# A change to a kernel

A Trainium2 kernel in raw Bass for eight cores. Each change is traced through the code before it is run; then its result is given, and at the end why.

## The inputs

From the reference program:

~~~python
kernel_name = 'mk_recurrent_d1_jaxref_1024_2bf1dd'
~~~

The reference program's inputs, by name, type and shape, before any split over the cores:

~~~text
L0_attn_u: float32 [8, 4096, 1024]
L0_attn_in_proj_w: float32 [4240, 1024]
L0_attn_conv_w: float32 [2176, 4]
L0_attn_conv_b: float32 [2176]
L0_attn_conv_w_bw: float32 [2176, 4]
L0_attn_conv_b_bw: float32 [2176]
L0_attn_dt_bias: float32 [16]
L0_attn_dt_bias_bw: float32 [16]
L0_attn_A_log: float32 [16]
L0_attn_A_b_log: float32 [16]
L0_attn_D: float32 [16]
L0_attn_D_b: float32 [16]
L0_attn_norm_w: float32 [2048]
L0_attn_out_proj_w: float32 [1024, 2048]
L0_ffn_weight: float32 [1024, 1024]
L0_ffn_bias: float32 [1024]
~~~

## The kernel

This version passes the check below. Parts that the changes do not touch are left out, as marked.

~~~python
import numpy as np
import ml_dtypes
from contextlib import ExitStack
import concourse.bass as bass
import concourse.mybir as mybir
from concourse.bass_utils import run_bass_kernel_spmd
F32 = mybir.dt.float32
BF16 = mybir.dt.bfloat16
FP8 = mybir.dt.float8e4
I32 = mybir.dt.int32
AF = mybir.ActivationFunctionType
ALU = mybir.AluOpType
BF = ml_dtypes.bfloat16
D = 1024
L = 4096
DIN = 2048
NH = 16
G = 256
NG = L // G
Q = 128
NC = L // Q
NEG = -1.0e30
EPS = 1e-5
TINY = 1e-30
ENGINES = ("pe", "act", "dve", "pool", "sp")
class Unit:
    def __init__(self, eng, steps, after, us, land, table, slot, turn, rank):
        self.eng, self.steps, self.after = eng, steps, after
        self.us, self.land, self.table, self.slot = us, land, table, slot
        self.turn, self.rank = turn, rank
        self.value = 0
        self.waits = []
        self.seen = {}
def flat(tokens):
    for t in tokens:
        if t is None:
            continue
        if isinstance(t, (list, tuple)):
            yield from flat(t)
        else:
            yield t
class Plan:
    def __init__(self):
        self.units = []
        self.turn = 0
        self.rank = None
    def put(self, eng, steps, after, us, table=None):
        if not isinstance(steps, list):
            steps = [steps]
        rank = self.turn if self.rank is None else self.rank
        land = 0.25 if eng == "pe" else 0.12
        self.units.append(Unit(eng, steps, sorted(set(flat(after))), us, land, table, None,
                               self.turn, rank))
        return len(self.units) - 1
    def dma(self, eng, slot, step, after, kb, us=0.5, rate=180.0, lat=None):
        land = lat or 2.0 + kb / rate
        rank = self.turn if self.rank is None else self.rank
        self.units.append(Unit(eng, [step], sorted(set(flat(after))), us, land, None, slot,
                               self.turn, rank))
        return len(self.units) - 1
# ... lines 61 to 84 left out
        done = self.done = [0.0] * n
        start = self.start = [0.0] * n
        know = {e: {} for e in ENGINES}
        count = self.count = {}
        free = dict.fromkeys(ENGINES, 0.0)
        can = {e: [] for e in ENGINES}
        table = None
        phase = sorted(u.turn for u in self.units if u.table)
        order = {e: [] for e in ENGINES}
        for i, u in enumerate(self.units):
            if not left[i]:
                can[u.eng].append((i, 0.0))
        for _ in range(n):
            best = None
            for e in ENGINES:
                ready = can[e]
                if e == "act":
                    ready = [x for x in ready if not self.units[x[0]].table
                             or self.units[x[0]].turn <= phase[0]]
                if ready:
                    at = max(free[e], min(t for _, t in ready))
                    if best is None or at < best[0]:
                        best = (at, e, ready)
            at, e, ready = best
            now = [x for x in ready if x[1] <= at]
            def rank(x):
                return self.units[x[0]].rank, x[0]
            pick = min(now, key=rank)
            can[e].remove(pick)
            i = pick[0]
            u = self.units[i]
            cost = u.us
            self.settle(i, know[e], count)
            cost += (0.1 if e == "pe" else 0.06) * len(u.waits)
            if u.table is not None and u.table != table:
                cost += 1.3
                table = u.table
            start[i] = at
            free[e] = at + cost
            done[i] = at + cost + u.land
            order[e].append(i)
            if e == "act" and u.table:
                phase.remove(u.turn)
            for j in nexts[i]:
                left[j] -= 1
                if not left[j]:
                    can[self.units[j].eng].append((j, max(done[t] for t in self.units[j].after)))
        return order
    def emit(self, eng, handle, sems, queue):
        units = [self.units[i] for i in queue]
        early = [[] for _ in units]
        if eng == "pe":
            for n in range(1, len(units)):
                if len(units[n - 1].steps) > 4:
                    early[n - 1] = [w for w in units[n].waits if w[2] < units[n - 1].value]
        for n, u in enumerate(units):
            for w in u.waits:
                if not n or w not in early[n - 1]:
                    handle.wait_ge(sems[w[0]], w[1])
            for k, step in enumerate(u.steps):
                if k == len(u.steps) - (4 if u.us < 1.2 else 2):
                    for w in early[n]:
                        handle.wait_ge(sems[w[0]], w[1])
                last = step(handle)
            last.then_inc(sems[u.slot or u.eng], 16 if u.slot else 1)
class Ring:
    def __init__(self, name, bufs):
        self.name, self.bufs = name, bufs
        self.free = [[] for _ in bufs]
        self.n = 0
    def take(self):
        i = self.n % len(self.bufs)
        self.n += 1
        return i, self.bufs[i], self.free[i]
    def give(self, i, tokens):
        self.free[i] = list(flat([tokens]))
    def all_free(self):
        return list(flat(self.free))
def pe_us(cols):
    return cols / 2300.0
def act_us(n):
    return 0.18 + n * 0.00083
def dve1(n):
    return 0.16 + n * 0.00104
def dve2(n):
    return 0.16 + n * 0.00052
def dve4(n):
    return 0.16 + n * 0.00027
def pool_us(n):
    return 0.3 + n * 0.0027
def build_consts():
    c = {}
    c["c_i128"] = np.eye(128, dtype=BF)
    tt = np.arange(128)[None, :] - np.arange(128)[:, None]
    mfw = np.where(tt < 0, NEG, 0.0).astype(np.float32)
    mbw = np.where(tt > 0, NEG, 0.0).astype(np.float32)
    tri = (tt >= 0).astype(np.float32)
    c["c_tri"] = np.stack([tri, np.ascontiguousarray(tri.T)])
    c["c_onesf"] = np.ones((128, 128), np.float32)
    rh = np.zeros((2, 128, NH, 128), dtype=BF)
    for i in range(3):
        for h in range(NH):
            rh[:, i * 16 + h, h, :] = 1.0
    for d, m in enumerate((mfw, mbw)):
        rh[d, 57 - d] = NEG
        rh[d, 64:128] = np.tile(m[0:64, 0:64], (1, 2))[:, None, :]
    c["c_rh"] = rh.reshape(2, 128, NH * 128)
    lt = np.zeros((128, 2, 2, 128), dtype=BF)
    lt[57, :, 0, 64:128] = 1.0
    lt[56, :, 1, 0:64] = 1.0
    for b in range(2):
        lt[64:128, :, b, b * 64:(b + 1) * 64] = np.eye(64, dtype=BF)[:, None, :]
    c["c_lt"] = lt
    spl = np.zeros((128, 2, 2, 64), dtype=BF)
    spl[:, 0, 0, 48:51] = 1.0
    spl[:, 1, 0, 52:55] = 1.0
    c["c_spl"] = spl
    c["c_ii"] = np.tile(np.eye(64, dtype=BF), (2, 1))
    on = np.zeros((128, 128), dtype=BF)
    on[0:3, :] = 1.0
    c["c_on3"] = on
    return c
def record(nc, dr, A, PS):
    P = Plan()
    put, dma = P.put, P.dma
    ar = A("ar", [128, 8 * 2320 + 8 * 2048], BF16)
    WX = 0
    WZ = 8 * 2320
    cd = A("cd", [128, 72, 64], BF16)
    ii = A("ii", [128, 64], BF16)
    i128 = A("i128", [128, 128], BF16)
    tri = A("tri", [128, 128], F32)
    onesf = A("onesf", [128, 128], F32)
    on3 = A("on3", [128, 128], BF16)
    ddiag = A("ddiag", [128, NH, 128], BF16)
    dvt = A("dvt", [128, NH], F32)
    cwt = A("cwt", [128, 72], F32)
    cbt = A("cbt", [128, 18], F32)
    dbt = A("dbt", [128, 32], F32)
    nega = A("nega", [128, 32], F32)
    nwt = A("nwt", [128, 16], F32)
    cst = A("cst", [128, 4], F32)
    stats = A("stats", [128, NC, 4], F32)
    dtall = A("dtall", [128, NC, NH], F32)
    ub = [A(f"u{i}", [128, D], F32) for i in range(2)]
    bns = A("bns", [128, 2, 12], F32)
    xn = A("xn", [128, D], BF16)
    xt = [A(f"xt{i}", [128, 8, G], BF16) for i in range(2)]
    stg = [A(f"stg{i}", [128, 4, 264], BF16) for i in range(5)]
    sbc = [A(f"sbc{i}", [128, 1, 264], BF16) for i in range(2)]
    cvx = [A(f"cvx{i}", [128, 4, G], BF16) for i in range(2)]
    cvb = [A(f"cvb{i}", [128, 2, G], BF16) for i in range(2)]
    xtm = [A(f"xtm{i}", [128, NH, 2, 128], BF16) for i in range(2)]
    btm = [A(f"btm{i}", [128, 2, 128], BF16) for i in range(2)]
    szb = [A(f"sz{i}", [128, DIN], BF16) for i in range(2)]
    eb = [A(f"e{i}", [128, 1024], BF16) for i in range(3)]
    gcb = [A("gc", [128, 1024], BF16)]
    gb = [A("g", [128, 2, 1024], BF16)]
    bwb = [A(f"bw{i}", [128, 1024], BF16) for i in range(2)]
    stt = [A(f"st{i}", [128, 1024], BF16) for i in range(2)]
    stmp = A("stmp", [128, 1024], F32)
    yzb = [A(f"yz{i}", [128, DIN], BF16) for i in range(3)]
    sq = A("sq", [128, 1024], BF16)
    rhb = [A("rh", [128, DIN], BF16)]
    lts = [A(f"lts{i}", [128, 2, 2, 128], BF16) for i in range(2)]
    ltt = [A("ltt", [128, 2, 128], BF16)]
    spl = [A("spl", [128, 2, 2, 64], BF16)]
    cbm = [A(f"cbm{i}", [128, G], BF16) for i in range(2)]
    dec = [A(f"dec{i}", [128, 8], F32) for i in range(2)]
    sm = [A(f"sm{i}", [128, 10, 32], F32) for i in range(2)]
    wb = [A(f"w{i}", [128, 32], BF16) for i in range(2)]
    rr = [A(f"rr{i}", [128, 5], F32) for i in range(2)]
    qs = [A("qs", [128, 3, 32], F32)]
    v8 = A("v8", [128, D], FP8)
    ost = [A("ost", [128, 512], F32)]
    fbs = A("fbs", [128, 8], F32)
    fbh = A("fbh", [128, 3, 8], BF16)
    xd2 = A("xd2", [128, DIN], BF16)
    xdn = xd2[:, 0:D]
    xdt = [xd2[:, D:DIN].rearrange("p (k t) -> p k t", k=8)]
    ps = PS("ps", [128, 4096], F32)
    WF = 0
    yt_o = 8192
    yb_o = yt_o + 2 * 2048
    fb_o = yb_o + 2048
    gf_o = fb_o + 1024
    WO = WZ
    PJ = Ring("pj", [ps[:, 0:512], ps[:, 512:1024]])
    CV = Ring("cv", [ps[:, 1024:2048]])
    SC = Ring("sc", [ps[:, 2048:3072], ps[:, 3072:4096]])
    U = Ring("u", ub)
    XT = Ring("xt", xt)
    STG = Ring("stg", stg)
    SBC = Ring("sbc", sbc)
    CVX = Ring("cvx", cvx)
    CVB = Ring("cvb", cvb)
    XTM = Ring("xtm", xtm)
    BTM = Ring("btm", btm)
    SZ = Ring("sz", szb)
    E = Ring("e", eb)
    GC = Ring("gc", gcb)
    GB = Ring("g", gb)
    BW = Ring("bw", bwb)
    ST = Ring("st", stt)
    YZ = Ring("yz", yzb[:2])
    UM = Ring("um", [yzb[2][:].bitcast(F32)])
    RH = Ring("rh", rhb)
    LTT = Ring("ltt", ltt)
    LTS = Ring("lts", lts)
    SPL = Ring("spl", spl)
    CBM = Ring("cbm", cbm)
    DEC = Ring("dec", dec)
    SMS = Ring("sms", sm)
    W = Ring("w", wb)
    RR = Ring("rr", rr)
    QS = Ring("qs", qs)
    XDN = Ring("xdn", [xdn])
    XDT = Ring("xdt", xdt)
    XN = Ring("xn", [xn])
    SQ = Ring("sq", [sq])
    STMP = Ring("stmp", [stmp])
    SCR = Ring("scr", [dr["scr"][i] for i in range(3)])
    def mm(out, lhsT, rhs, start, stop):
        return lambda e: e.matmul(out, lhsT, rhs, start=start, stop=stop)
    def act(out, in_, func, bias=None, scale=None, accum=None):
        kw = {}
        if bias is not None:
            kw["bias"] = bias
        if scale is not None:
            kw["scale"] = scale
        if accum is not None:
            kw["accum_out"] = accum
        return lambda e: e.activation(out, in_, func, **kw)
    def tt(out, a, b, op):
        return lambda e: e.tensor_tensor(out, a, b, op=op)
    def ts(out, a, s1, op0, s2=None, op1=None):
        if op1 is None:
            return lambda e: e.tensor_scalar(out, a, s1, None, op0=op0)
        return lambda e: e.tensor_scalar(out, a, s1, s2, op0=op0, op1=op1)
    def stt_(out, a, s, b, op0, op1):
        return lambda e: e.scalar_tensor_tensor(out, a, s, b, op0=op0, op1=op1)
    def cp(out, a):
        return lambda e: e.tensor_copy(out, a)
    def go(out, in_, **kw):
        return lambda e: e.dma_start(out=out, in_=in_, **kw)
    t_u0 = []
    for i in range(2):
        t_u0.append(dma("sp", f"u{i}", go(ub[i][:], dr["u"][L - (i + 1) * Q:L - i * Q, :]), [], 512,
                        lat=6.0 + 2 * i))
    k_ii = dma("sp", "k0", go(ii[:], dr["c_ii"]), [], 16, lat=8.0)
    k_cw = dma("sp", "k5", go(cwt[:], dr["cw"][1]), [], 36, lat=9.0)
    k_al = dma("sp", "k8", go(nega[:], dr["alog"][1]), [], 16, lat=10.0)
    k_dtb = dma("sp", "k7", go(dbt[:], dr["dtb"][1]), [], 16, lat=12.0)
    k_tri = dma("sp", "k1", go(tri[:], dr["c_tri"][1]), [], 64, lat=14.0)
    k_onf = dma("sp", "k2", go(onesf[:], dr["c_onesf"]), [], 64, lat=16.0)
    k_cb = dma("sp", "k6", go(cbt[:], dr["cb"][1]), [], 9, lat=18.0)
    k_spl = dma("sp", "k12", go(spl[0][:], dr["c_spl"]), [], 128, lat=20.0)
    SPL.free = [[k_spl]]
    c0 = put("dve", lambda e: e.memset(cst[:, 0:1], EPS), [], 0.1)
    c1 = put("dve", lambda e: e.memset(cst[:, 1:2], 1.0), [], 0.1)
    c2 = put("dve", lambda e: e.memset(cst[:, 2:3], TINY), [], 0.1)
    k_cst = [c0, c1, c2]
    epsb, oneb, tinyb = cst[:, 0:1], cst[:, 1:2], cst[:, 2:3]
    wxb = [ar[:, WX + b * 2048:WX + (b + 1) * 2048].rearrange("p (k m) -> p k m", k=8)
           for b in range(9)]
    wxb[8] = ar[:, WX + 8 * 2048:WX + 8 * 2048 + 1024].rearrange("p (k m) -> p k m", k=8)
    wdt = ar[:, WX + 9 * 2048:WX + 9 * 2048 + 128].rearrange("p (k m) -> p k m", k=8)
    wzb = [ar[:, WZ + b * 4096:WZ + (b + 1) * 4096].rearrange("p (k m) -> p k m", k=8)
           for b in range(4)]
    k_wdt = dma("pool", "wdt", go(wdt, dr["wdt"]), [], 64, us=1.0, lat=8.0)
    k_wx = [None] * 9
    for n, b in enumerate((8, 0, 1, 2, 3, 4, 5, 6, 7)):
        k_wx[b] = dma("pool", f"wx{b}", go(wxb[b], dr["wx"][b] if b < 8 else dr["wbc"]), [t_u0[0]],
                      1024, us=0.6,
                      lat=4.0 + 3.4 * n)
    k_i = dma("sp", "k4", go(i128[:], dr["c_i128"]), [k_wx[2]], 32, lat=6.0)
    k_dv = dma("sp", "k9", go(dvt[:], dr["dvec"][1]), [k_wx[2]], 8, lat=7.0)
    k_rh = dma("sp", "k110", go(rhb[0][:], dr["c_rh"][1]), [k_wx[4]], 512, lat=9.0)
    RH.free = [[k_rh]]
    for i in range(2):
        LTS.free[i] = [dma("sp", f"k16{i}", go(lts[i][:], dr["c_lt"]), [k_wx[4]], 128, lat=9.0)]
    k_wz = []
    for b in range(4):
        k_wz.append(dma("pool", f"wz{b}", go(wzb[b], dr["wz"][b]), [k_wx[7 - 2 * (b == 0)], k_wz[b - 1:b]],
                        2048, us=0.6, lat=9.5))
    k_on3 = dma("sp", "k3", go(on3[:], dr["c_on3"]), [k_wz[3]], 32)
    k_nw = dma("sp", "k10", go(nwt[:], dr["normw"]), [k_wz[3]], 8)
    k_fb = dma("sp", "k13", go(fbs[:], dr["fb"].rearrange("o (p j) -> (o p) j", p=128)), [k_wz[3]], 4)
    tok = k_fb
    P.rank = 3
    for i in range(3):
        c_ = put("dve", cp(fbh[:, i, :], fbs[:]), [tok], 0.19)
        if i < 2:
            tok = put("dve", tt(fbs[:], fbs[:], fbh[:, i, :], ALU.subtract), [c_], 0.19)
    k_fbd = dma("sp", "k14", go(dr["fbd"].rearrange("i (p j) -> p i j", p=128), fbh[:]), [c_], 6)
    P.rank = None
    def conv_weights(k_cw, after):
        out = []
        for j in range(6):
            sl = slice(j * 12, (j + 1) * 12)
            out.append(put("dve", tt(
                cd[:, sl, :], ii[:].unsqueeze(1).broadcast_to([128, 12, 64]),
                cwt[:, sl].unsqueeze(2).broadcast_to([128, 12, 64]), ALU.mult),
                [k_ii, k_cw, after], dve1(768)))
        return out
    def head_params(k_al, k_dv, after, after_dd):
        a = put("act", act(nega[:], nega[:], AF.Exp), [k_al, after], 0.3, table="exp")
        b = put("dve", ts(nega[:], nega[:], -1.0, ALU.mult), [a], 0.19)
        P.rank = P.turn + 1.5
        dd = put("dve", tt(
            ddiag[:], i128[:].unsqueeze(1).broadcast_to([128, NH, 128]),
            dvt[:].unsqueeze(2).broadcast_to([128, NH, 128]), ALU.mult),
            [k_i, k_dv, after_dd], dve1(2048))
        P.rank = None
        return b, dd
    t_cd = conv_weights(k_cw, [])
    t_nega, t_dd = head_params(k_al, k_dv, [], [])
    t_par = {"cd": t_cd, "cb": k_cb, "dtb": k_dtb, "nega": t_nega, "dd": t_dd, "tri": k_tri}
    def layer_norm(ci, xt_i, xt_buf, xt_free):
        ui, u, ufree = U.take()
        if ci >= NC - 2:
            t_u = t_u0[NC - 1 - ci]
        else:
            t_u = dma("sp", f"u{ui}", go(u[:], dr["u"][ci * Q:(ci + 1) * Q, :]), [ufree], 512)
        bn = bns[:, ui, :]
        a = put("dve", lambda e: e.bn_stats(bn[:, 0:6], u[:, 0:512]), [t_u], dve1(512))
        b = put("dve", lambda e: e.bn_stats(bn[:, 6:12], u[:, 512:1024]), [t_u], dve1(512))
        c = put("dve", lambda e: e.bn_aggr(stats[:, ci, 0:2], bn), [a, b], 0.21)
        d = put("act", act(stats[:, ci, 2:3], stats[:, ci, 1:2], AF.Ln, bias=epsb),
                [c, k_cst], 0.3, table="exp")
        f = put("act", act(stats[:, ci, 2:3], stats[:, ci, 2:3], AF.Exp, scale=-0.5), [d], 0.3,
                table="exp")
        xi, x, xfree = XN.take()
# ... lines 418 to 425 left out
    def ffn_input(ci, ui, u, t_x, t_m, t_r):
        k = put("pool", ts(u[:], u[:], stats[:, ci, 0:1], ALU.subtract), [t_m, t_x], pool_us(700))
        x, i, t_v, t = quantize(u, [k, t_r], ci)
        U.give(ui, [t_v])
        di, d, dfree = XDT.take()
        h = dma("sp", f"xd{di}", go(d[:], x[:].rearrange("p (k f) -> p k f", k=8),
                                   transpose=True), [t, dfree], 256, us=1.2, rate=100.0)
        XDN.give(i, [h])
        s = dma("sp", f"xds{di}", go(dr["sp_xd"][ci], d[:]), [h], 256)
        XDT.give(di, [s])
        return s
# ... lines 437 to 501 left out
    class Scan:
        def __init__(self, c, dc, cg, xm, bm, z, par, anchor):
            self.c, self.dc, self.cg, self.xg, self.bg = c, dc, cg, xm, bm
            self.z, self.par, self.anchor = z, par, anchor
            self.es, self.ds, self.ys, self.gates, self.sqs, self.ms = [], [], [], [], [], []
# ... lines 507 to 553 left out
        def outputs(self, hf):
# ... lines 555 to 564 left out
            for a in range(4):
                for j in range(2):
                    h = hf * 8 + 2 * a + j
                    steps.append(mm(sp[:, j * 512 + a * 128:j * 512 + (a + 1) * 128],
                                    e[:, (2 * a + j) * 128:(2 * a + j + 1) * 128],
                                    xg[:, h, c, :], a == 0, False))
            p2 = put("pe", steps, [t_e, self.cg["t_x"], sfree], 0.46)
            E.give(ei, [p2])
            steps = []
            for a in range(4):
                for j in range(2):
                    pr = hf * 4 + a
                    steps.append(mm(sp[:, j * 512 + a * 128:j * 512 + (a + 1) * 128],
                                    self.cf[j * 64:(j + 1) * 64, pr * 128:(pr + 1) * 128],
                                    st[j * 64:(j + 1) * 64, pr * 128:(pr + 1) * 128],
                                    False, a == 3))
            p3 = put("pe", steps, [p2, self.v0, self.st[1]], 0.23)
            self.ys.append(p3)
# ... lines 583 to 589 left out
            qi, sqb, qfree = SQ.take()
            a3 = put("act", act(sqb[:], yz[:, half], AF.Square, scale=DIN ** -0.5,
                                accum=rr_[:, hf:hf + 1]),
                     [v3, qfree, self.rr_free], act_us(1024) + 0.2)
# ... lines 594 to 636 left out
    def scan_pair(a, b):
        a.factors()
        a.weights(0)
        a.weights(1)
        b.weights(0)
        a.outputs(0)
        b.weights(1)
        a.outputs(1)
        a.carry()
        a.norm()
        b.factors()
        b.outputs(0)
        b.outputs(1)
        b.carry()
        b.norm()
# ... lines 652 to 712 left out
    def start_state():
        i, buf, free = ST.take()
        t = put("pool", lambda e: e.memset(buf[:], 0.0), [free], 1.0)
        state["i"], state["buf"], state["tok"] = i, buf, t
# ... lines 717 to 720 left out
    def ffn_weight_tile(m):
        mi, u, mfree = UM.take()
        t_u = dma("sp", "um", go(u, dr["fwt"][m * Q:(m + 1) * Q, :]), [mfree], 512)
        x, i, t_v, t = quantize(u, [t_u], None)
        UM.give(mi, [t_v])
        di, d, dfree = XDT.take()
        h = dma("sp", f"xd{di}", go(d[:], x[:].rearrange("p (k f) -> p k f", k=8),
                                   transpose=True), [t, dfree], 256, us=1.2, rate=100.0)
        XDN.give(i, [h])
        s = dma("sp", f"xds{di}", go(dr["wf"][m], d[:]), [h], 256)
        XDT.give(di, [s])
        wf_stores.append(s)
    v8r = Ring("v8", [v8])
    def quantize(src, toks, ci):
        qi, q, qfree = QS.take()
        mx, sc, s64 = [q[:, j, :] for j in range(3)]
        rq = mx
        s3 = src[:].rearrange("p (b f) -> p b f", b=32)
# ... lines 739 to 741 left out
        if ci is None:
            b = put("dve", ts(sc, mx, 1.0 / 7.5, ALU.mult, 1e-30, ALU.max), [a], 0.19)
        else:
            b0 = put("dve", ts(sc, mx, stats[:, ci, 2:3], ALU.mult), [a], 0.19)
            b = put("dve", ts(sc, sc, 1.0 / 7.5, ALU.mult, 1e-30, ALU.max), [b0], 0.19)
        c = put("dve", lambda e: e.reciprocal(rq, sc), [b], 0.35)
        if ci is None:
            d = put("dve", ts(rq, rq, 2.0 ** -6, ALU.mult), [c], 0.19)
        else:
            d = put("dve", ts(rq, rq, stats[:, ci, 2:3], ALU.mult, 2.0 ** -6, ALU.mult), [c], 0.19)
        f = put("dve", ts(s64, sc, 64.0, ALU.mult), [b], 0.19)
        vi, v, vfree = v8r.take()
        g = put("dve", lambda e: e.tensor_tensor(
            v[:].rearrange("p (b f) -> p b f", b=32), s3,
            rq.unsqueeze(2).broadcast_to([128, 32, 32]), op=ALU.mult, saturate=False),
            [d, vfree], dve1(1024))
        xi, x, xfree = XDN.take()
# ... lines 759 to 767 left out
    def a_norm(g):
        xi, xt_, xfree = XT.take()
        hs = [layer_norm(2 * g + c, xi, xt_, xfree) for c in (1, 0)]
        last_a["ln"] = [x[1] for x in hs]
        return {"xt": (xi, xt_, [x[0] for x in hs], []), "um": [x[2] for x in hs],
                "xd": []}
# ... lines 774 to 814 left out
                    for k in range(8):
                        steps.append(mm(pj[:, j * G:(j + 1) * G],
                                        wxb[b][:, k, j * 128:(j + 1) * 128], xt_[:, k, :],
                                        k == 0, k == 7))
                p = put("pe", steps, [t_xt, k_wx[b], pfree], pe_us(16 * G))
                xt_use.append(p)
                a = put("act", act(qb[:, 2 * i:2 * i + 2, 0:G],
                                   pj.rearrange("p (j t) -> p j t", j=2), AF.Copy), [p, qfree],
                        act_us(512))
                PJ.give(pi, [a])
                evs.append(a)
            if g == NG - 1:
                t_h = put("pool", lambda e, qb=qb: e.memset(qb[:, :, G:G + 3], 0.0), [qfree], 0.2)
            else:
                hqi, hb, ht, hk = halo[q]
                t_h = put("pool", cp(qb[:, :, G:G + 3], hb[:, :, 0:3]), [ht, qfree], 0.2)
                STG.give(hqi, [hk, t_h])
            s = dma("sp", f"sxs{qi}", go(dr["sp_x"][:, q * 4:(q + 1) * 4, g * G:(g + 1) * G],
                                         qb[:, :, 0:G]), [evs], 256)
            quarters.append((qb, [evs, t_h]))
            q_keep.append((qi, s))
            halo[q] = (qi, qb, evs, None)
            sp_x.append(s)
        halo["bc"] = (si, sb_, t_sb, None)
        last_a["wx"] = list(xt_use)
        spill[g] = {"x": sp_x, "bc": sp_bc, "z": {}, "y": {}, "xd": fr["xd"]}
        fr.update(quarters=quarters, bc=bc, q_keep=q_keep, z={})
    def a_conv(g, fr):
        xm, bm = XTM.take(), BTM.take()
        cg = conv_group(1, t_par, fr["quarters"], fr["bc"], xm, bm)
        for q in range(4):
            halo[q] = halo[q][:3] + ([cg["q_used"][q], fr["q_keep"][q][1]],)
        halo["bc"] = halo["bc"][:3] + ([cg["bc_used"], spill[g]["bc"]],)
        last_a["cd"] = cg["q_used"], cg["bc_used"], cg["t_cvb"]
        fr.update(xm=xm, bm=bm, cg=cg)
    def a_z(g, fr, c):
        xi, xt_, t_xt, xt_use = fr["xt"]
        zi, z, zfree = SZ.take()
        evs = []
        for nq in range(4):
            pi, pj, pfree = PJ.take()
            steps = [mm(pj, xt_[:, k, c * Q:(c + 1) * Q], wzb[nq][:, k, :], k == 0, k == 7)
                     for k in range(8)]
            p = put("pe", steps, [t_xt[1 - c], k_wz[nq], pfree], pe_us(8 * 512))
            xt_use.append(p)
            a = put("act", act(z[:, nq * 512:(nq + 1) * 512], pj, AF.Silu), [p, zfree],
                    act_us(512), table="silu")
            PJ.give(pi, [a])
            evs.append(a)
        s = dma("sp", f"szs{zi}", go(dr["sp_z"][2 * g + c], z[:]), [evs], 512)
        spill[g]["z"][c] = s
        fr["z"][c] = (zi, z, evs, s)
        if c == 0:
            XT.give(xi, xt_use)
        last_a["wz"] = list(xt_use)
    def free_group(fr, scans):
        dc, cg, xm, bm = fr["dc"], fr["cg"], fr["xm"], fr["bm"]
        XTM.give(xm[0], [[s_.p4, s_.ys] for s_ in scans])
        BTM.give(bm[0], [s_.x0 for s_ in scans])
        CVB.give(cg["cvb_i"], [[s_.ys for s_ in scans], cg["t_bt"], cg["t_cb"]])
        CBM.give(cg["cb_i"], [s_.ms for s_ in scans])
        LTS.give(dc["lt_i"], [s_.ds for s_ in scans])
        W.give(dc["w_i"], [s_.x0 for s_ in scans])
        RH.give(dc["rh"][0], [s_.ds for s_ in scans])
        GB.give(dc["g"][0], [s_.uses for s_ in scans])
    def a_scan(g, fr):
        scans = [Scan(c, fr["dc"], fr["cg"], fr["xm"][1], fr["bm"][1], fr["z"][c][1:3], t_par, 0)
                 for c in (1, 0)]
        scan_pair(*scans)
        for sc in scans:
            zi, z, evs, s = fr["z"][sc.c]
            SZ.give(zi, [sc.gates, s])
            t = dma("sp", f"sys{sc.yz_i}", go(dr["sp_y"][2 * g + sc.c], sc.yz[:]), [sc.tok], 512)
            YZ.give(sc.yz_i, [t])
            spill[g]["y"][sc.c] = t
        return scans
    def a_ffn_inputs(g, fr):
        for x in fr["um"]:
            fr["xd"].append(ffn_input(*x))
    fr = {NG - 1: a_norm(NG - 1)}
    P.turn = 1
    a_ffn_inputs(NG - 1, fr[NG - 1])
    P.turn = 0
    a_decays(NG - 1, fr[NG - 1])
    a_front(NG - 1, fr[NG - 1])
    P.turn = 1
    a_conv(NG - 1, fr[NG - 1])
    P.turn = 0
    fr[NG - 2] = a_norm(NG - 2)
    P.turn, P.rank = 2, 0.5
    a_front(NG - 2, fr[NG - 2])
    P.turn, P.rank = 1, None
    for c in (1, 0):
        a_z(NG - 1, fr[NG - 1], c)
    a_ffn_inputs(NG - 2, fr[NG - 2])
    for g in range(NG - 1, -1, -1):
        i = NG - g
        P.turn = 2 * i
        scans = a_scan(g, fr[g])
        free_group(fr[g], scans)
        dc = fr[g]["dc"]
        last_a["scan"] = scans
        if g:
            P.rank = P.turn - 0.5
            a_decays(g - 1, fr[g - 1])
            P.rank = None
            if g < NG - 1:
                a_front(g - 1, fr[g - 1])
        if g > 1:
            fr[g - 2] = a_norm(g - 2)
        P.turn = 2 * i + 1
        if g > 1:
            a_ffn_inputs(g - 2, fr[g - 2])
        if g:
            a_conv(g - 1, fr[g - 1])
            for c in (1, 0):
                a_z(g - 1, fr[g - 1], c)
        if 2 <= i <= 9:
            ffn_weight_tile(i - 2)
        if g == NG - 4:
            for b in range(4):
                wo_casts.append(dma("pool", f"wo{b}", go(dr["wob"][:, b * 4:(b + 1) * 4, :],
                                                         dr["wo"][:, b * 4:(b + 1) * 4, :]),
                                    [k_wz, scans[0].p4, wo_casts[b - 1:b]], 2048, us=1.0,
                                    rate=130.0))
    P.turn = 2 * NG
    for q in range(4):
        STG.give(halo[q][0], [halo[q][3]])
    SBC.give(halo["bc"][0], [halo["bc"][3]])
    YZ.bufs.append(yzb[2])
    YZ.free.append(UM.free[0])
    YZ.n = 2 * NG
    old = last_a["wx"]
    done_dt = [dc["t_w"], dc["t_lt"]]
    k_cw2 = dma("sp", "k5", go(cwt[:], dr["cw"][0]), [t_cd], 36)
    k_cb2 = dma("sp", "k6", go(cbt[:], dr["cb"][0]), [last_a["cd"], t_par["cb"], CV.all_free()], 9)
    k_dtb2 = dma("sp", "k7", go(dbt[:], dr["dtb"][0]), [done_dt], 16)
    k_al2 = dma("sp", "k8", go(nega[:], dr["alog"][0]), [done_dt], 16)
    k_dv2 = dma("sp", "k9", go(dvt[:], dr["dvec"][0]), [t_dd], 8)
    k_tri2 = dma("sp", "k1", go(tri[:], dr["c_tri"][0]), [done_dt], 64)
    k_rh2 = dma("sp", "k110", go(rhb[0][56:128, :], dr["c_rh"][0, 56:128, :]), [RH.free], 288)
    RH.free = [[k_rh2]]
    wfv = ar[:, WF:WF + 8192].rearrange("p (m k f) -> p m k f", m=8, k=8)
    k_wf = dma("sp", "wfl", go(wfv, dr["wf"].rearrange("m p k f -> p m k f")),
               [old, wf_stores], 2048)
    t_cd2 = conv_weights(k_cw2, [last_a["cd"]])
    t_nega2, t_dd2 = head_params(k_al2, k_dv2, [done_dt],
                                 [e[2] for s_ in last_a["scan"] for e in s_.es])
    t_par = {"cd": t_cd2, "cb": k_cb2, "dtb": k_dtb2, "nega": t_nega2, "dd": t_dd2,
             "tri": k_tri2}
    fbt = ar[:, fb_o:fb_o + 1024]
    z_fb = put("pool", lambda e: e.memset(fbt, 0.0), [old], 0.9)
    k_fbt = dma("sp", "k15", go(fbt[0:3, :], dr["fbd"]), [k_fbd, z_fb], 6)
    start_state()
    YT = Ring("yt", [ar[:, yt_o + i * 2048:yt_o + (i + 1) * 2048].rearrange(
        "p (k t) -> p k t", k=16) for i in range(2)])
    YB = Ring("yb", [ar[:, yb_o + i * 2048:yb_o + (i + 1) * 2048] for i in range(1)])
    GF = Ring("gf", [ar[:, gf_o + i * 1024:gf_o + (i + 1) * 1024] for i in range(2)])
    for r in (YT, YB, GF):
        for i in range(len(r.bufs)):
            r.free[i] = [last_a["wx"]]
    XD = Ring("xdl", [xt[i // 2][:].rearrange("p k t -> p (k t)")[
        :, i % 2 * 1024:(i % 2 + 1) * 1024].rearrange("p (k t) -> p k t", k=8) for i in range(4)])
    XD.free = [XT.free[i // 2] for i in range(4)]
    ost.append(ar[:, gf_o + 2048:gf_o + 3072].bitcast(F32))
    OS = Ring("ost", ost)
    OS.free[1] = [last_a["wx"]]
    U.bufs.append(xd2[:].bitcast(F32))
    U.free.append(list(flat([XDN.free[0], XDT.free[0]])))
    U.n = 0
    outs = []
    def ffn_chunk(ci):
        di, xd_, dfree = XD.take()
        h = dma("sp", f"xdl{di}", go(xd_, dr["sp_xd"][ci]),
                [dfree, spill[ci // 2]["xd"][1 - ci % 2]], 256)
        gi, gf, gfree = GF.take()
        evs, ps_ = [], []
        for nh in range(2):
            pi, pj, pfree = PJ.take()
            steps = [mm(pj, xd_[:, k, :], wfv[:, nh * 4:(nh + 1) * 4, k, :], k == 0, False)
                     for k in range(8)]
            steps.append(mm(pj, on3[:], fbt[:, nh * 512:(nh + 1) * 512], False, True))
            p = put("pe", steps, [h, k_wf, k_fbt, k_on3, pfree], pe_us(9 * 512))
            ps_.append(p)
            a = put("act", act(gf[:, nh * 512:(nh + 1) * 512], pj, AF.Silu), [p, gfree],
                    act_us(512), table="silu")
            PJ.give(pi, [a])
            evs.append(a)
        XD.give(di, ps_)
        return {"g": (gi, gf, evs)}
    def b_front(g):
        t0 = g * G
        lo = 3 if g == 0 else 0
        si, sb_, sfree = SBC.take()
        t_sb = dma("sp", f"sbl{si}", go(sb_[:, 0, 1 + lo:G + 4],
                                       dr["sp_bc"][:, t0 - 3 + lo:t0 + G]),
                   [sfree, spill[g]["bc"], spill[max(g - 1, 0)]["bc"]], 64)
        tb = [t_sb]
        if g == 0:
            tb.append(put("pool", lambda e: e.memset(sb_[:, :, 0:4], 0.0), [sfree], 0.2))
        bc = (si, sb_, tb)
        quarters, qi_ = [], []
        for q in range(4):
            qi, qb, qfree = STG.take()
            t = dma("sp", f"sxl{qi}", go(qb[:, :, 1 + lo:G + 4],
                                        dr["sp_x"][:, q * 4:(q + 1) * 4, t0 - 3 + lo:t0 + G]),
                    [qfree, spill[g]["x"][q], spill[max(g - 1, 0)]["x"][q]], 256)
            tq = [t]
            if g == 0:
                tq.append(put("pool", lambda e, qb=qb: e.memset(qb[:, :, 0:4], 0.0), [qfree], 0.2))
            quarters.append((qb, tq))
            qi_.append(qi)
        xm, bm = XTM.take(), BTM.take()
        cg = conv_group(0, t_par, quarters, bc, xm, bm)
        for q in range(4):
            STG.give(qi_[q], [cg["q_used"][q]])
        SBC.give(si, [cg["bc_used"]])
        return {"xm": xm, "bm": bm, "cg": cg, "loads": [t_sb, [t[0] for _, t in quarters]]}
    def b_scan(g, fr):
        scans = []
        for c in range(2):
            zi, z, zfree = SZ.take()
            t_z = dma("sp", f"szl{zi}", go(z[:], dr["sp_z"][2 * g + c]), [zfree, spill[g]["z"][c]],
                      512)
            sc = Scan(c, fr["dc"], fr["cg"], fr["xm"][1], fr["bm"][1], (z, [t_z]), t_par, Q - 1)
            sc.z_i = zi
            scans.append(sc)
        scan_pair(*scans)
        for sc in scans:
            SZ.give(sc.z_i, [sc.gates])
            bi, yb, bfree = YB.take()
            t_yb = dma("sp", f"ybl{bi}", go(yb, dr["sp_y"][2 * g + sc.c]),
                       [bfree, spill[g]["y"][sc.c]], 512)
            yz = sc.yz
            v = put("dve", tt(yz[:], yz[:], yb, ALU.add), [sc.tok, t_yb], dve2(2048))
            YB.give(bi, [v])
            yi, yt, yfree = YT.take()
            t_yt = dma("sp", f"yt{yi}", go(yt, yz[:].rearrange("p (k f) -> p k f", k=16),
                                          transpose=True), [v, yfree], 512, us=2.4, rate=150.0)
            YZ.give(sc.yz_i, [t_yt])
            sc.yt = yi, yt, t_yt
        return scans
    def b_out(g, sc, ff, c):
        ci = 2 * g + c
        yi, yt, t_yt = sc.yt
        ui, u, ufree = U.take()
        t_u = dma("sp", f"u{ui}", go(u[:], dr["u"][ci * Q:(ci + 1) * Q, :]), [ufree], 512)
        gi, gf, t_g = ff["g"]
        us_, mu, pp = [], [], []
        for nh in range(2):
            hs_ = slice(nh * 512, (nh + 1) * 512)
            pi, pj, pfree = PO.take()
            p = None
            for kk in range(0, 16, 8):
                steps = [mm(pj, yt[:, k, :], wov[:, k, hs_], k == 0, k == 15)
                         for k in range(kk, kk + 8)]
                p = put("pe", steps, [t_yt, t_wo, pfree, p], pe_us(8 * 512))
            pp.append(p)
            oi, o, ofree = OS.take()
            m = put("dve", tt(o[:, 0:512], pj, gf[:, hs_], ALU.mult), [p, t_g, ofree], dve1(512))
            PO.give(pi, [m])
            mu.append(m)
            v = put("pool", tt(u[:, hs_], u[:, hs_], o[:, 0:512], ALU.add), [m, t_u],
                    pool_us(512))
            OS.give(oi, [v])
            us_.append(v)
        t_o = dma("sp", f"os{ui}", go(dr["out"][ci * Q:(ci + 1) * Q, :], u[:]), us_, 512)
        YT.give(yi, pp)
        U.give(ui, [t_o])
        GF.give(gi, mu)
    PO = Ring("po", [ps[:, 0:512]])
    PF = Ring("pf", [ps[:, 512:1024]])
    PO.free, PF.free = [PJ.free[0]], [PJ.free[1]]
    PJ.bufs, PJ.free, PJ.n = PF.bufs, PF.free, 0
    base = P.turn
    P.rank = base - 0.5
    dcs = {0: decays(0, None, t_par, None)}
    P.rank = None
    P.turn = base + 1
    front = b_front(0)
    wov = ar[:, WO:WO + 16384].rearrange("p (k m) -> p k m", k=16)
    t_wo = []
    k_wo = []
    for b in range(4):
        k_wo.append(dma("sp", f"wol{b}", go(
            wov[:, b * 4:(b + 1) * 4, :], dr["wob"][:, b * 4:(b + 1) * 4, :]),
            [last_a["wz"], wo_casts, front["loads"], k_wo[b - 1:b]], 1024, lat=6.5))
        for k in range(b * 4, b * 4 + 4):
            w_ = wov[:, k, :]
            if k % 2:
                t_wo.append(put("act", act(w_, w_, AF.Copy, scale=nwt[:, k:k + 1]),
                                [k_wo[b], k_nw], act_us(1024)))
            else:
                t_wo.append(put("dve", ts(w_, w_, nwt[:, k:k + 1], ALU.mult), [k_wo[b], k_nw],
                                dve4(1024)))
    late = []
    for g in range(NG):
        P.turn = base + 2 * g + 2
        front["dc"] = dcs[g]
        scans = b_scan(g, front)
        free_group(front, scans)
        if g < NG - 1:
            P.rank = P.turn - 0.5
            dcs[g + 1] = decays(g + 1, None, t_par, None)
            P.rank = None
        if g:
            for c in range(2):
                b_out(g - 1, old_scans[c], ffs[c], c)
        old_scans = scans
        P.turn += 1
        if g < NG - 1:
            front = b_front(g + 1)
        ffs = [ffn_chunk(2 * g + c) for c in range(2)]
    for c in range(2):
        b_out(NG - 1, old_scans[c], ffs[c], c)
    return P
def build_nc():
    nc = bass.Bass("TRN2", target_bir_lowering=False)
    dr = {}
    def dram(name, shape, dt, kind):
        dr[name] = nc.dram_tensor(name, shape, dt, kind=kind).ap()
    for name, shape in [("u", [L, D]), ("wx", [8, 128, 8, 256]), ("wbc", [128, 8, 128]), ("wdt", [128, 8, 16]),
                        ("wz", [4, 128, 8, 512]), ("wo", [128, 16, D]), ("fwt", [D, D]),
                        ("fb", [1, D]), ("cw", [2, 128, 72]), ("cb", [2, 128, 18]),
                        ("dtb", [2, 128, 32]), ("alog", [2, 128, 32]), ("dvec", [2, 128, 16]),
                        ("normw", [128, 16]), ("c_tri", [2, 128, 128]),
                        ("c_onesf", [128, 128])]:
        dram(name, shape, F32, "ExternalInput")
    for name, shape in [("c_i128", [128, 128]), ("c_ii", [128, 64]),
                        ("c_rh", [2, 128, DIN]), ("c_lt", [128, 2, 2, 128]),
                        ("c_spl", [128, 2, 2, 64]), ("c_on3", [128, 128])]:
        dram(name, shape, BF16, "ExternalInput")
    dram("out", [L, D], F32, "ExternalOutput")
    for name, shape in [("sp_x", [128, NH, L]), ("sp_bc", [128, L]), ("sp_z", [NC, 128, DIN]),
                        ("sp_y", [NC, 128, DIN]), ("scr", [3, 2, 64, 128]),
                        ("wf", [8, 128, 8, 128]), ("sp_xd", [NC, 128, 8, 128]), ("fbd", [3, D]),
                        ("wob", [128, 16, D])]:
        dram(name, shape, BF16, "Internal")
    def A(name, shape, dt):
        return nc.sbuf_tensor(name, shape, dt).__enter__()
    def PS(name, shape, dt):
        return nc.psum_tensor(name, shape, dt).__enter__()
    plan = record(nc, dr, A, PS)
    order = plan.queues()
    count = plan.count
    with ExitStack() as st:
        sems = {n: st.enter_context(nc.semaphore("s_" + n)) for n in count}
        block = st.enter_context(nc.Block())
        @block.sync
        def _(eng):
            plan.emit("sp", eng, sems, order["sp"])
            for name, value in count.items():
                eng.wait_ge(sems[name], value)
        @block.scalar
        def _(eng):
            plan.emit("act", eng, sems, order["act"])
        @block.vector
        def _(eng):
            plan.emit("dve", eng, sems, order["dve"])
        @block.tensor
        def _(eng):
            plan.emit("pe", eng, sems, order["pe"])
        @block.gpsimd
        def _(eng):
            plan.emit("pool", eng, sems, order["pool"])
    return nc
def both(a, b, shape):
    return np.ascontiguousarray(np.stack([np.broadcast_to(x, shape) for x in (a, b)]))
def lay_out(inputs):
    f = {k: np.asarray(v, np.float32) for k, v in inputs.items()}
    w = f["L0_attn_in_proj_w"]
    out = {}
    wt = w.T.reshape(8, 128, -1).transpose(1, 0, 2)
    zt, xt = wt[:, :, 0:2048], wt[:, :, 2048:4096]
    bt, ct, dt = wt[:, :, 4096:4160], wt[:, :, 4160:4224], wt[:, :, 4224:4240]
    xt = xt.reshape(128, 8, 8, 2, 2, 64).copy()
    xt[:, :, :, 1] = xt[:, :, :, 1, ::-1]
    out["wx"] = xt.reshape(128, 8, 8, 256).transpose(2, 0, 1, 3)
    out["wbc"] = np.concatenate([bt, ct], axis=2)
    out["wdt"] = dt
    out["wz"] = zt.reshape(128, 8, 4, 512).transpose(2, 0, 1, 3)
    out["wo"] = f["L0_attn_out_proj_w"].T.reshape(16, 128, D).transpose(1, 0, 2)
    out["fwt"] = f["L0_ffn_weight"]
    out["fb"] = f["L0_ffn_bias"][None, :]
    out["normw"] = f["L0_attn_norm_w"].reshape(16, 128).T
    def tiles(x):
        x = x.reshape(x.shape[0], -1)
        x = np.concatenate([x[0:2112], x[2048:2112], x[2112:2176], x[2112:2176]])
        return x.reshape(18, 128, -1)
    def rows(x):
        return x.transpose(1, 0, 2).reshape(128, -1)
    def swapped(x):
        x = x.reshape(9, 2, 2, 64, -1).copy()
        x[:, 1] = x[:, 1, ::-1]
        return x.reshape(18, 128, -1)
    out["cw"] = np.stack([rows(swapped(tiles(f[k])))
                          for k in ("L0_attn_conv_w", "L0_attn_conv_w_bw")])
    out["cb"] = np.stack([rows(tiles(f["L0_attn_conv_b"])), rows(tiles(f["L0_attn_conv_b_bw"]))])
    out["dtb"] = both(np.tile(f["L0_attn_dt_bias"], 2), np.tile(f["L0_attn_dt_bias_bw"], 2),
                      (128, 32))
    out["alog"] = both(np.tile(f["L0_attn_A_log"], 2), np.tile(f["L0_attn_A_b_log"], 2), (128, 32))
    out["dvec"] = both(f["L0_attn_D"], f["L0_attn_D_b"], (128, 16))
    return {k: np.ascontiguousarray(v) for k, v in out.items()}
def kernel(**inputs):
    nc = build_nc()
    base = lay_out(inputs)
    base.update(build_consts())
    u = np.ascontiguousarray(np.asarray(inputs["L0_attn_u"], np.float32))
    in_maps = []
    for b in range(8):
        m = dict(base)
        m["u"] = u[b]
        in_maps.append(m)
    res = run_bass_kernel_spmd(nc, in_maps, core_ids=list(range(8)))
    return np.stack([res.results[b]["out"] for b in range(8)])
~~~

## The check

Each version is built for the chip and then run in the instruction-level simulator with its race detector on. The run must end, and the outputs must be finite and agree with the reference within bounds. A version can fail by a data race, a semaphore race, a deadlock, NaN or inf, wrong values, a read of memory that it has not written, or a refusal by the build. The simulator fills memory that was never written with NaN and refuses most reads of bytes that still belong to an earlier tile.

## Change 1, to the kernel above

~~~diff
--- before.py
+++ after.py
@@ -237,8 +237,8 @@
     xtm = [A(f"xtm{i}", [128, NH, 2, 128], BF16) for i in range(2)]
     btm = [A(f"btm{i}", [128, 2, 128], BF16) for i in range(2)]
     szb = [A(f"sz{i}", [128, DIN], BF16) for i in range(2)]
-    eb = [A(f"e{i}", [128, 1024], BF16) for i in range(3)]
-    gcb = [A("gc", [128, 1024], BF16)]
+    eb = [A(f"e{i}", [128, 1024], BF16) for i in range(4)]
+    gcb = [A(f"gc{i}", [128, 1024], BF16) for i in range(2)]
     gb = [A("g", [128, 2, 1024], BF16)]
     bwb = [A(f"bw{i}", [128, 1024], BF16) for i in range(2)]
     stt = [A(f"st{i}", [128, 1024], BF16) for i in range(2)]
@@ -259,6 +259,8 @@
     ost = [A("ost", [128, 512], F32)]
     fbs = A("fbs", [128, 8], F32)
     fbh = A("fbh", [128, 3, 8], BF16)
+    ybb = A("yb", [128, DIN], BF16)
+    ytb = A("yt", [128, DIN], BF16)
     xd2 = A("xd2", [128, DIN], BF16)
     xdn = xd2[:, 0:D]
     xdt = [xd2[:, D:DIN].rearrange("p (k t) -> p k t", k=8)]
@@ -967,8 +969,9 @@
     k_fbt = dma("sp", "k15", go(fbt[0:3, :], dr["fbd"]), [k_fbd, z_fb], 6)
     start_state()
     YT = Ring("yt", [ar[:, yt_o + i * 2048:yt_o + (i + 1) * 2048].rearrange(
-        "p (k t) -> p k t", k=16) for i in range(2)])
-    YB = Ring("yb", [ar[:, yb_o + i * 2048:yb_o + (i + 1) * 2048] for i in range(1)])
+        "p (k t) -> p k t", k=16) for i in range(2)]
+        + [ytb[:].rearrange("p (k t) -> p k t", k=16)])
+    YB = Ring("yb", [ar[:, yb_o:yb_o + 2048], ybb[:]])
     GF = Ring("gf", [ar[:, gf_o + i * 1024:gf_o + (i + 1) * 1024] for i in range(2)])
     for r in (YT, YB, GF):
         for i in range(len(r.bufs)):
@@ -1042,6 +1045,9 @@
         scan_pair(*scans)
         for sc in scans:
             SZ.give(sc.z_i, [sc.gates])
+        return scans
+    def b_sum(g, scans):
+        for sc in scans:
             bi, yb, bfree = YB.take()
             t_yb = dma("sp", f"ybl{bi}", go(yb, dr["sp_y"][2 * g + sc.c]),
                        [bfree, spill[g]["y"][sc.c]], 512)
@@ -1053,7 +1059,6 @@
                                           transpose=True), [v, yfree], 512, us=2.4, rate=150.0)
             YZ.give(sc.yz_i, [t_yt])
             sc.yt = yi, yt, t_yt
-        return scans
     def b_out(g, sc, ff, c):
         ci = 2 * g + c
         yi, yt, t_yt = sc.yt
@@ -1120,6 +1125,7 @@
         if g:
             for c in range(2):
                 b_out(g - 1, old_scans[c], ffs[c], c)
+        b_sum(g, scans)
         old_scans = scans
         P.turn += 1
         if g < NG - 1:
@@ -1129,7 +1135,7 @@
         b_out(NG - 1, old_scans[c], ffs[c], c)
     return P
 def build_nc():
-    nc = bass.Bass("TRN2", target_bir_lowering=False)
+    nc = bass.Bass("TRN2", target_bir_lowering=False, dynamic_dma_scratch_size=8192)
     dr = {}
     def dram(name, shape, dt, kind):
         dr[name] = nc.dram_tensor(name, shape, dt, kind=kind).ap()
~~~

### Trace

1. The diff, hunk by hunk.
- Hunk 1: `eb` goes from 3 to 4 buffers and `gcb` from 1 to 2, each [128, 1024] bf16; rings E and GC.
- Hunk 2: new tensors `ybb` ("yb") and `ytb` ("yt"), each [128, 2048] bf16.
- Hunk 3: ring YT grows to 3 (`ytb` is slot 2), ring YB to 2 (`ybb` is slot 1); new DMA semaphores `yt2`, `ybl1`.
- Hunks 4 and 5: the tail of `b_scan` (load of `yb`, add, transpose into `yt`, `YZ.give`) becomes `b_sum`.
- Hunk 6: `b_sum(g, scans)` is recorded after `b_out(g - 1, ...)`.
- Hunk 7: `dynamic_dma_scratch_size=8192`.

2. Left out: `settle`, the head of `queues`, most of `Scan` (where E, GC and YZ are taken), `decays`, `conv_group`. The verdict does not rest on them.

3. SBUF, bytes per partition, passing version.
- ar 34944×2 = 69888; cd 9216 → 79104.
- ii 128, i128 256, tri 512, onesf 512, on3 256, ddiag 4096 → 84864.
- dvt 64, cwt 288, cbt 72, dbt 128, nega 128, nwt 64, cst 16, stats 512, dtall 2048 → 88184.
- ub 8192, bns 96, xn 2048, xt 8192 → 106712.
- stg 5×2112 = 10560, sbc 1056, cvx 4096, cvb 2048 → 124472.
- xtm 16384, btm 1024, szb 8192 → 150072.
- eb 6144, gc 2048, g 4096, bw 4096, st 4096, stmp 4096 → 174648.
- yz 12288, sq 2048, rh 4096 → 193080.
- lts 2048, ltt 512, spl 512, cbm 1024, dec 64, sm 2560, w 128, rr 40, qs 384 → 200352.
- v8 1024, ost 2048, fbs 32, fbh 48, xd2 4096 → 207600.

The change adds 2048 + 2048 + 4096 + 4096 = 12288, giving 219888. The Trainium skill, "SBUF — State Buffer", gives 224 KiB (229376) active per partition, less a 16 KiB descriptor scratch. The old limit is about 212,800, which 219888 would exceed by about 7,000. With the 8192-byte scratch the limit is about 221,000 and about 1,100 bytes remain. Rounding each tensor to 32 bytes adds 24 (cbt), 16 (cst), 32 (sbc), 24 (rr) and 16 (fbh), 112 in all: 220000, which fits. Rounding to 64 bytes adds under 500. The allocation fits by about 1 KiB, provided nothing else is reserved; that is not in the printed lines.

4. Is the smaller scratch enough for the Pool-queue DMAs? These are `wdt`, `wx0`–`wx8`, `wz0`–`wz3` and `wo0`–`wo3`, all casting fp32 to bf16. The Trainium skill, "Debugging Trainium Hangs", warns that too many descriptors for the carveout hang a Pool-queue DMA. Descriptors are 16 bytes, so 8192 bytes hold 512 per partition. Each DMA has 128 rows, contiguous in the source (`wx[b]` 8 KiB, `wz[b]` 16 KiB per row), 8 rows per engine. `k_wz[b - 1:b]` and `wo_casts[b - 1:b]` chain those two sets one at a time. The nine `wx` loads all wait only on `t_u0[0]` and can be queued together: 9×8 = 72 rows per engine, 144 pieces at 4096 bytes each. That is below 512. How the builder counts against the scratch, the Trainium skill does not say.

5. Ring YZ after `YZ.give` moved. Phase A takes YZ 32 times; then `YZ.bufs.append(yzb[2])` and `YZ.n = 2 * NG` = 32.
- g=0: takes 32%3 = 2 and 33%3 = 0. Slot 2 waits on `UM.free[0]`, slot 0 on its phase-A store. `b_sum(0)` gives both.
- g=1: slots 1 and 2; slot 2's tokens are `t_yt` of g=0, recorded one trip earlier.
- g=7: n = 46, 47, slots 1 and 2. g=15: n = 62, 63, slots 2 and 0.

Between `b_scan(g)` and `b_sum(g)` come `free_group`, `decays` and `b_out`; `b_out` takes U, PO and OS only. `b_sum(g)` precedes `b_scan(g + 1)`, so every give is recorded before the next take of its slot.

6. Ring YT, three slots, two takes per trip. In the old order `b_scan(g)` took YT before `b_out(g - 1)` gave it, so with two slots the tokens read were stale. In the new order:
- g=0: slots 0, 1, `yfree` = `last_a["wx"]`.
- g=1: `b_out(0)` reads slots 0, 1 and runs `YT.give(yi, pp)`; `b_sum(1)` takes slots 2 and 0. Slot 0 waits on `pp` of chunk 0.
- g=2: `b_out(1)` gives 2 and 0; `b_sum(2)` takes 1 and 2, waiting on `pp` of chunks 1 and 2.
- g=15: takes n = 30, 31, slots 0 and 1, last read for chunks 27 and 28, both given. The final `b_out` loop reads them.

`pp` holds the last `p` of each `nh`; the kk=0 unit is chained in by `[t_yt, t_wo, pfree, p]`. Every reader of a slot is therefore covered before the overwrite. `sc.yt` is set in `b_sum(g)` and first read in trip g+1.

7. First writes of the new buffers. `ytb` is written whole (16×128) by the transposing DMA `yt2`, and matmuls read it after `t_yt`. It is bf16 in SBUF, issued from SP like the other transposes, so one transpose stream remains. The Trainium skill, "DMA: Bandwidth & Descriptors", asks for a 32-byte aligned destination. The unrounded offset of `ytb` holds 72 + 16 + 40 + 48 = 176 plus multiples of 32 (sbc's pair is 1056 = 33×32), so it is 16 off without rounding. `xd2`, already a transpose destination, sat at that same residue and moves by 12288 = 384×32. An allocator that did not round would have misaligned `xdt`; whatever placement serves `xd2` serves `ytb`, 4096 bytes before it.

8. Ring YB. c=0 uses `ar[:, 12288:14336]` (yb_o = 8192 + 4096), the old range; c=1 uses `ybb`. `t_yb` writes all 2048 columns and `v` waits on `[sc.tok, t_yb]`. `YB.give(bi, [v])` guards the next load. The loop `for r in (YT, YB, GF)` runs over `len(r.bufs)`, so the new slots get initial tokens.

9. Semaphores. `yt{yi}` and `ybl{bi}` are one per slot. The next DMA on `yt{i}` waits on `pp`, which waits on the previous `t_yt`; the next on `ybl{i}` waits on `v`, which waits on the previous load. One DMA is in flight per semaphore. `count` creates the two new ones, and SP's final waits cover them.

10. Rings E and GC. For E, `E.give(ei, [p2])` returns the matmul readers, and a longer ring only delays reuse. The question is whether the removed reuse edges also ordered something else. The printed consumers name their own inputs (`[t_e, self.cg["t_x"], sfree]`, `[p2, self.v0, self.st[1]]`). The writers of `e` and `gc` are left out; no printed line initialises either by name.

11. Deadlock. Every `after` token is an earlier unit, and each queue is emitted in the order of one list schedule. `b_sum` keeps `P.turn` unchanged and adds no unit with a table, so `phase` is as before. No cycle arises from the printed lines.

12. Weighing. No fault is found in the printed lines. The open risks, in the order met: a refusal for SBUF space (about 1 KiB spare), then the halved scratch, then an ordering inside `Scan` that leaned on ring reuse. The riskiest new access is the transpose overwriting a YT slot, closed by `[v, yfree]` with `YT.give(yi, pp)` now recorded before the take. The version is expected to pass.

Verdict before the run: it passes the check (chance of passing: 74 in 100).

### Result

The version passed the check. It also gave the right result on a Trainium2 chip.

## Why change 1 passed

A near version failed with a data race:

~~~text
RaceCondition: Single-core race (core 0)
WRITE(ar) without proper synchronization with prior op READ(ar) which is PE instruction #8396, but this WRITE is only synchronized with PE instructions through #8386. The current op is SDMA packets on HWDGE queue of SP (qSPDynamicHW) engines 0,1,2,3,4,5,6,7,8,9,10,11,12,13,14,15 (#561 on engine 0).
Prior Instruction I-16981 :  PE Matmult out=[dt.float32@ps_set:[[4096, 128], [1, 512]]] in=[dt.bfloat16@ar_set+19072:[[34944, 128], [1, 512]], dt.bfloat16@ar_set+10240:[[34944, 128], [1, 128]]] start_tensor_calc=True stop_tensor_calc=False tile_size=(128, 128) tile_position=(0, 0) 
[cut]
~~~

From that version to this one:

~~~diff
--- before.py
+++ after.py
@@ -261,4 +261,5 @@
     fbh = A("fbh", [128, 3, 8], BF16)
     ybb = A("yb", [128, DIN], BF16)
+    ytb = A("yt", [128, DIN], BF16)
     xd2 = A("xd2", [128, DIN], BF16)
     xdn = xd2[:, 0:D]
@@ -969,5 +970,6 @@
     start_state()
     YT = Ring("yt", [ar[:, yt_o + i * 2048:yt_o + (i + 1) * 2048].rearrange(
-        "p (k t) -> p k t", k=16) for i in range(2)])
+        "p (k t) -> p k t", k=16) for i in range(2)]
+        + [ytb[:].rearrange("p (k t) -> p k t", k=16)])
     YB = Ring("yb", [ar[:, yb_o:yb_o + 2048], ybb[:]])
     GF = Ring("gf", [ar[:, gf_o + i * 1024:gf_o + (i + 1) * 1024] for i in range(2)])
@@ -1044,4 +1046,7 @@
         for sc in scans:
             SZ.give(sc.z_i, [sc.gates])
+        return scans
+    def b_sum(g, scans):
+        for sc in scans:
             bi, yb, bfree = YB.take()
             t_yb = dma("sp", f"ybl{bi}", go(yb, dr["sp_y"][2 * g + sc.c]),
@@ -1055,5 +1060,4 @@
             YZ.give(sc.yz_i, [t_yt])
             sc.yt = yi, yt, t_yt
-        return scans
     def b_out(g, sc, ff, c):
         ci = 2 * g + c
@@ -1122,4 +1126,5 @@
             for c in range(2):
                 b_out(g - 1, old_scans[c], ffs[c], c)
+        b_sum(g, scans)
         old_scans = scans
         P.turn += 1
~~~

The weak point is the transposing DMA that overwrites a `YT` slot. The deciding rule comes from the code: `Ring.take` returns `self.free[i]` as it stands when the plan is recorded, so a take recorded before the matching `give` carries old tokens.

In the near version `YT.take()` sat in `b_scan(g)`, ahead of `b_out(g - 1)` and its `YT.give(yi, pp)`. With two slots, `yfree` omitted the matmuls reading the previous group's data. The message fits: `ar_set+10240` is `yt_o + 2048`, slot 1, k=0; `ar_set+19072` is `WO` 18560 + 512, `wov` at k=0, `nh` 1. The SP write, likely `yt1`, was ordered only through PE #8386; the read is #8396.

Here `b_sum(g, scans)` follows `b_out(g - 1, ...)`, so `[v, yfree]` holds `pp` of the slot's last readers. The order is what matters: three slots in the old order would still take slot 0 at g=1 before its give, and two slots in the new order would be covered (both not run).

The original passing kernel had the same stale take. No printed token covered it; likely its schedule placed those matmuls ahead of something `v` already waited on, an order the added buffers shifted. `settle` is left out, so that is not established.

The trace in hindsight. Step 6 decided it: it named the stale tokens of the old order, the near version's fault, and its slot numbers recount correctly. It did not ask what protected the original kernel.

Step 4 is false in "144 pieces at 4096 bytes each": `wbc` rows are 8×128×4 = 4096 bytes, so 8×16 + 8 = 136.

The result settles the space doubt (219888 of about 221,000 bytes); the chip run shows the 8192-byte scratch and `ytb`'s placement worked there.

Steps 5, 9 and 10 rested on left-out lines (`YZ` takes, `count`, the writers of `e` and `gc`); step 4's descriptor model was a guess, and step 7, which argued from `xd2` and needed no particular rounding, assumed that tensors are placed in the order of their calls.

To carry over. When buffers are added or code is moved in a kernel whose rings hand out wait tokens at record time, walk each ring for the first trips and check that every `take` is recorded after the `give` naming that slot's latest readers. A take recorded earlier may pass under one schedule and race under another.
